# A change to a kernel

A Trainium2 kernel in raw Bass. Each change is traced through the code before it is run; then its result is given, and at the end why.

## The inputs

From the reference program:

~~~python
kernel_name = 'mk_seq_postln_d2_jaxref_r8_f0d519'
~~~

The reference program's inputs, by name, type and shape:

~~~text
L0_attn_x: float32 [4, 1024, 128]
L0_attn_in_proj_w: float32 [772, 128]
L0_attn_conv_w: float32 [512, 4]
L0_attn_conv_b: float32 [512]
L0_attn_dt_bias: float32 [4]
L0_attn_A_log: float32 [4]
L0_attn_D: float32 [4]
L0_attn_norm_w: float32 [256]
L0_attn_out_proj_w: float32 [128, 256]
L0_attn_gate_w: float32 [512, 128]
L0_attn_up_w: float32 [512, 128]
L0_attn_down_w: float32 [128, 512]
L0_attn_mixer_scale: float32 [128]
L0_attn_mlp_scale: float32 [128]
L0_ffn_W: float32 [8, 128, 128]
L0_ffn_b: float32 [8, 128]
L0_ffn_Wg: float32 [8, 128]
L0_ffn_bg: float32 [8]
L1_attn_ln_g: float32 [128]
L1_attn_ln_b: float32 [128]
L1_attn_w_qkv: float32 [128, 384]
L1_attn_b_qkv: float32 [384]
L1_attn_w_rel: float32 [8, 16]
L1_attn_w_out: float32 [128, 128]
L1_attn_b_out: float32 [128]
L1_ffn_w_gate: float32 [128, 8]
L1_ffn_c_fc: float32 [8, 128, 384]
L1_ffn_c_proj: float32 [8, 192, 128]
~~~

## The kernel

This version passes the check below. Parts that the changes do not touch are left out, as marked.

~~~python
from contextlib import ExitStack
import numpy as np
import concourse.bass as bass
from concourse import mybir
F32 = mybir.dt.float32
BF16 = mybir.dt.bfloat16
I32 = mybir.dt.int32
U32 = mybir.dt.uint32
ALU = mybir.AluOpType
ACT = mybir.ActivationFunctionType
AX = mybir.AxisListType
P = 128
# ... lines 13 to 15 left out
NT = L // P
HALF = L // 2
HT = NT // 2
D_INNER = 256
NSTATE = 128
SSM_HEADS = 4
SSM_DIM = D_INNER // SSM_HEADS
TAPS = 4
CONV_TILES = (D_INNER + 2 * NSTATE) // P
# ... lines 25 to 29 left out
HD = D // HEADS
QUAD = 4
# ... lines 32 to 37 left out
OWN_ROWS = len(PARTS) * HD
# ... lines 39 to 41 left out
VSTEP = HD + 1
# ... lines 43 to 57 left out
PROJECTED = [(0, n) for n in range(6)] + [(1, n) for n in range(6)]
CONVOLVED = [i for i, (H, n) in enumerate(PROJECTED) if n < CONV_TILES]
N_PROJ = len(PROJECTED)
N_CONV = len(CONVOLVED)
# ... lines 62 to 71 left out
TURN_NO = {kind_b: i for i, kind_b in enumerate(TURNS)}
# ... lines 73 to 82 left out
def build(nc, t):
    with ExitStack() as ctx:
        def sb(name, shape, dt=F32):
            return ctx.enter_context(nc.sbuf_tensor(name, shape, dt))
# ... lines 87 to 96 left out
        ident = sb("ident", [P, P])
        ident16 = sb("ident16", [P, P], BF16)
        ones = sb("ones", [P, P])
        ones16 = sb("ones16", [P, P], BF16)
        upto = sb("upto", [P, P])
        after = sb("after", [P, P])
# ... lines 103 to 106 left out
        w_in = sb("w_in", [P, 2 * D_INNER + 2 * NSTATE + SSM_HEADS])
        conv_w = sb("conv_w", [P, CONV_TILES, TAPS])
        conv_b = sb("conv_b", [P, CONV_TILES])
        dt_bias = sb("dt_bias", [P, SSM_HEADS])
        a_neg = sb("a_neg", [P, SSM_HEADS])
# ... lines 112 to 127 left out
        w_qkv = sb("w_qkv", [P, 3 * D])
        b_q = sb("b_q", [P, 1])
        b_k = sb("b_k", [P, 1])
        b_v = sb("b_v", [P, D])
        w_proj = sb("w_proj", [P, D])
        b_proj = sb("b_proj", [P, D])
        rel_own = sb("rel_own", [P, 1])
        rel_other = sb("rel_other", [P, 1])
        M_COLS, T_COLS = 16396, 14136
        space = sb("space", [P, M_COLS + T_COLS])
        M, T = space[:, 0:M_COLS], space[:, M_COLS:M_COLS + T_COLS]
        raw = M[:, 0:4108].rearrange("p (f n) -> p f n", f=CONV_TILES)
# ... lines 140 to 149 stand in the diff
        AQ = M[0:SCORE_ROWS + SHIFT_PARTS, 0:8192].bitcast(BF16).rearrange("p (h n) -> p h n", h=HEADS)
        BK = M[0:SCORE_ROWS + SHIFT_PARTS, 8192:16384].bitcast(BF16).rearrange("p (h n) -> p h n", h=HEADS)
        hidT = T[:, 0:4096].rearrange("p (f n) -> p f n", f=HID_TILES)
        junk = T[:, 0:1024].rearrange("p (t d) -> p t d", t=NT)
        x1n = T[:, 2048:3072].rearrange("p (t d) -> p t d", t=NT)
        silu_g = T[:, 4096:5120].rearrange("p (s n) -> p s n", s=2)
        g3T = T[0:3 * E, 5120:5632].bitcast(BF16)
        gT = T[0:E, 5632:6656]
        xs = T[:, 6656:8704].rearrange("p (s n) -> p s n", s=XS_SLOTS)
        qrest = T[:, 5632:6656]
        qf = T[:, 6656:7680]
        kf = T[:, 7680:8704]
# ... lines 162 to 190 left out
        mix_sq = sb("mix_sq", [P, NT])
        rstd_mix = sb("rstd_mix", [P, NT])
        ss = sb("ss", [P, NT])
        rstd3 = sb("rstd3", [P, NT])
        o_rec = sb("o_rec", [P, HT, QUAD])
        smax = sb("smax", [P, 2, 16])
        shift16 = sb("shift16", [P, SHIFT_PARTS, 16], BF16)
        shiftT = sb("shiftT", [SHIFT_PARTS * 16, P], BF16)
        dtz = sb("dtz", [P, NT, SSM_HEADS])
        dtu = sb("dtu", [P, NT, SSM_HEADS])
        dts = sb("dts", [P, NT, SSM_HEADS])
        dts2 = sb("dts2", [P, NT, SSM_HEADS])
# ... lines 203 to 209 stand in the diff
        hst = sb("hst", [P, 2, SSM_HEADS, SSM_DIM])
        hdec = sb("hdec", [P, SSM_HEADS, SSM_DIM])
        lg = sb("lg", [P, NT, E])
        sc = sb("sc", [P, NT, E])
        red = sb("red", [P, NT])
        top8 = sb("top8", [P, NT, 8])
        idx8 = sb("idx8", [P, NT, 8], U32)
        idxf = sb("idxf", [P, NT, 8])
        pick = sb("pick", [P, TOPK, NT, E])
        pw = sb("pw", [P, TOPK, NT, E])
        gsel = sb("gsel", [P, NT, E])
        grest = sb("grest", [P, NT, E])
# ... lines 222 to 236 left out
        def carve(cols):
            place[0] += cols
            assert place[0] <= M_COLS
            return M[:, place[0] - cols:place[0]]
# ... lines 241 to 247 left out
        place[0] = 0
        res = carve(B * NT * TOPK * D).rearrange("p (b t d) -> p b t d", b=B, t=NT)
        fin = carve(B * NT * D).rearrange("p (b t d) -> p b t d", b=B, t=NT)
        fin_mv = carve(4 * NT).rearrange("p (s t k) -> p s t k", s=2, t=NT)
        fin_var = carve(2 * NT).rearrange("p (s t) -> p s t", s=2)
        fin_rstd = carve(2 * NT).rearrange("p (s t) -> p s t", s=2)
        fin_shift = carve(2 * NT).rearrange("p (s t) -> p s t", s=2)
        ex_ids = sb("ex_ids", [P, 2, CAP_TILES], U32)
        ps = ctx.enter_context(nc.psum_tensor("ps", [P, 8, HALF], F32))
        def sem(name):
            return ctx.enter_context(nc.semaphore(name))
        S = type("Stages", (), {n: sem(n) for n in """
# ... lines 260 to 267 stand in the diff
            qk_psum v_psum q_ready k_ready q_part k_part q_rest k_rest v_ready rows_stored v_stored dve_step
            pos_back rows_back0 rows_back1 rows_back2 rows_back3 v_back0 v_back1
            s_psum s_max shift_hi shift_cut shiftT_psum shiftT_sb shift_stored shift_back
            st_psum p_ready pv_done pv_evac pvT_psum o_recip o_ready tbank_free
            oT_psum oT_sb proj_out res_bias x3_kept pick16_ready rank_psum slot_ready row_ids scattered rows_out
            """.split()})
        x_loaded = [sem(f"x_loaded{s}") for s in range(2)]
        v_back = S.v_back0, S.v_back1
        rows_back = S.rows_back0, S.rows_back1, S.rows_back2, S.rows_back3
        ex_loaded = [sem(f"ex_loaded{s}") for s in range(EX_SLOTS)]
        ex_tr, ex_xT_ready, ex_up, ex_silu_ready, ex_hid_ready, ex_down, ex_out_ready, ex_ids_ready, all_scattered = (
            sem(n) for n in "ex_tr ex_xT_ready ex_up ex_silu_ready ex_hid_ready ex_down ex_out_ready ex_ids_ready "
# ... lines 280 to 298 left out
        def bank(i):
            return ps[:, i, :]
        def tiles4(i):
            return ps[:, i, :].rearrange("p (t d) -> p t d", t=HT)
        def per_tile(ap):
            return ap.unsqueeze(2).to_broadcast([P, ap.shape[1], D])
# ... lines 305 to 311 left out
        TRB, STUB, SEGB, YB, OUTB = 0, 1, 2, 3, 4
        SB, STB, PVB, TB = 0, 4, 6, 7
        MIX_BANK = OUTB, YB
        def proj_bank(i):
            return OUTB if i % 2 == 0 else YB
# ... lines 317 to 330 left out
        ] + [(d_col[SSM_DIM * (h % 2):SSM_DIM * (h % 2 + 1), h // 2:h // 2 + 1], row(t["D"][h:h + 1], SSM_DIM))
             for h in range(SSM_HEADS)] + [
# ... lines 333 to 344 left out
        LAST_MAMBA = max(s for s, (m, p, q) in enumerate(SLOTS) if m is not None)
        @block.sync
        def _(sp):
# ... lines 348 to 362 left out
            sp.dma_start(expert_in.rearrange("(p c) d -> p c d", p=P),
                         blank[:].unsqueeze(1).to_broadcast([P, E * CAPACITY // P, ROW])).then_inc(S.zero_filled, 16)
# ... lines 365 to 367 left out
            def store_rows(b):
                for s in range(3):
                    sp.wait_ge(S.q_part, 3 * b + s + 1)
                    for n, (qp, kp) in enumerate(PARTS):
# ... lines 372 to 375 left out
                    for n, (qp, kp) in enumerate(PARTS):
# ... lines 377 to 386 left out
            def position_rows():
                sp.wait_ge(S.pos_stored, 2 * 16)
                for n, (qp, kp) in enumerate(PARTS):
                    lo = OWN_ROWS + HD * n
                    sp.dma_start(AQ[lo:lo + HD, :, :], pos_q_parts[qp].unsqueeze(1)
                                 .to_broadcast([HD, HEADS, L])).then_inc(S.pos_back, 16)
                    sp.dma_start(BK[lo:lo + HD, :, :], pos_k_parts[kp]).then_inc(S.pos_back, 16)
                sp.dma_start(BK[SCORE_ROWS:SCORE_ROWS + SHIFT_PARTS].rearrange("p h (r n) -> p (h r) n", n=P),
                             ones16[0:SHIFT_PARTS].unsqueeze(1).to_broadcast([SHIFT_PARTS, HEADS * NT, P])).then_inc(S.pos_back, 16)
            def values_of(b):
                sp.dma_start(v_now[:, b % 2].rearrange("p t n -> p (t n)"), v_rows[b]).then_inc(v_back[b % 2], 16)
            for s, (m, p, q) in enumerate(SLOTS):
# ... lines 399 to 401 left out
                if s == LAST_MAMBA + 1:
                    sp.wait_ge(S.x1_ready, 2 * B)
# ... lines 404 to 458 left out
        def _(pe):
            def transposes(src, dst, done, n=HT):
                for i in range(n):
                    last = nc.tensor.transpose(tile(dst, i), src(i), ident[:])
                last.then_inc(done, 1)
            def tile(a, n):
                return a[:, n * P:(n + 1) * P]
            def mm(out, lhsT, rhs, first=True, last=True):
                return nc.tensor.matmul(out, lhsT, rhs, start=first, stop=last)
            def turned(kind, b):
                return 2 * TURN_NO[kind, b]
            def input_turned(b):
                pe.wait_ge(S.in_norm, 2 * b + 2)
                if b >= 1:
                    pe.wait_ge(S.xdt_ready, NT * b)
                    pe.wait_ge(S.gm_ready, NT * b)
                    pe.wait_ge(S.btok_ready, NT * b)
                    pe.wait_ge(S.h_ready, NT * b)
                    pe.wait_ge(S.mix_var, 2 * b)
                for H, to in enumerate((TRB, STUB)):
                    transposes(lambda i: xin_n[:, H * HT + i, :], bank(to), S.in_T_psum)
# ... lines 480 to 486 stand in the diff
                last.then_inc(S.dt_psum, 1)
# ... lines 488 to 494 stand in the diff
                H, n = PROJECTED[i]
                pe.wait_ge(S.in_T, 2 * b + H + 1)
                if i >= 2:
                    pe.wait_ge(S.proj_used, N_PROJ * b + i - 1)
                elif b >= 1:
                    pe.wait_ge(S.x1_ready, 2 * b - 1 + i)
                mm(bank(proj_bank(i)), tile(w_in, (n + 2) % 6), xinT[:, half(H)]).then_inc(S.proj_psum, 1)
            def chunk_front(b, c):
                if c == 0:
                    pe.wait_ge(S.xbc_ready, N_CONV * b + CONV_TILES)
                if c == HT:
                    pe.wait_ge(S.xbc_ready, N_CONV * b + N_CONV)
                if c >= 1:
                    pe.wait_ge(S.xdt_ready, NT * b + c)
                    pe.wait_ge(S.gm_ready, NT * b + c)
                    pe.wait_ge(S.btok_ready, NT * b + c)
                for i, f in enumerate((0, 1, 2)):
                    nc.tensor.transpose(tile(bank(TRB), i), tile(xbc[:, f], c), ident[:])
                mm(tile(bank(TRB), 3), tile(xbc[:, 2], c), tile(xbc[:, 3], c)).then_inc(S.tr_psum, 1)
            def chunk_after(b, c):
                pe.wait_ge(S.aU_ready, NT * b + c + 1)
# ... lines 516 to 532 stand in the diff
                elif c % 2 == 0:
# ... lines 534 to 546 stand in the diff
                pe.wait_ge(S.sq_ready, HT * b + 2 * H + 2)
# ... lines 548 to 553 stand in the diff
                for i in range(HT):
                    n = H * HT + i
                    for j in range(2):
                        mm(tile(bank(MIX_BANK[H]), i), tile(zg[:, j], n), w_out[:, j], j == 0, j == 1)
                    for j in range(2):
                        last = mm(bank(STUB)[:, n:n + 1], tile(y1[:, j], n), ones[:, 0:1], j == 0, j == 1)
                last.then_inc(S.mix_psum, 1)
            def rows_turned_tail(b):
                pe.wait_ge(S.xs_ready, 2 * E * (b + 1))
                for H in range(2):
                    pe.wait_ge(S.normed, 6 * b + 4 + H + 1)
                    transposes(lambda i: xn[:, H * HT + i, :], bank(6 + H), S.xT_psum)
            def qkv(b):
                for i in range(2):
                    for H in range(2):
# ... lines 569 to 572 left out
                        mm(bank(((5, 6), (7, 5))[i][H]), tile(w_qkv, i), xnT[:, half(H)]).then_inc(S.qk_psum, 1)
                for H in range(2):
                    pe.wait_ge(*((S.q_ready, 2 * b + 2), (S.k_ready, 2 * b + 1))[H])
                    for i in range(HT):
                        last = mm(tile(bank(6 + H), i), tile(xnT, H * HT + i), w_qkv[:, 2 * D:3 * D])
# ... lines 578 to 584 left out
            def hidden(b, n):
# ... lines 586 to 594 left out
                mm(bank(mlp_bank(2 * n)), tile(w_gate, f), xnT[:, half(H)]).then_inc(S.mlp_psum, 1)
                if n >= 1:
                    pe.wait_ge(S.gate_silu, 2 * HID_TILES * b + n)
                mm(bank(mlp_bank(2 * n + 1)), tile(w_up, f), xnT[:, half(H)]).then_inc(S.mlp_psum, 1)
            def down(b, H):
                pe.wait_ge(S.late_ready, N_LATE)
                pe.wait_ge(S.hid_ready, 2 * HID_TILES * b + 2 * HID_TILES - 1 + H)
                for i in range(HT):
                    for f in range(HID_TILES):
                        last = mm(tile(bank(5 + H), i), tile(hidT[:, f], H * HT + i), w_down[:, f], f == 0, f == HID_TILES - 1)
                last.then_inc(S.down_psum, 1)
            def rows_turned_moe(b):
                pe.wait_ge(S.hid_ready, 2 * HID_TILES * (b + 1))
                for H, to in enumerate((7, 5)):
                    pe.wait_ge(S.normed, 6 * b + H + 1)
                    transposes(lambda i: x2[:, H * HT + i, :], bank(to), S.xT_psum)
            def route(to, w):
                for i in range(NT):
                    last = mm(bank(to)[:, E * i:E * i + E], tile(xnT, i), w[:])
# ... lines 614 to 618 left out
            def gates_turned(b):
                pe.wait_ge(S.gsel_ready, b + 1)
                for n in range(NT):
                    last = nc.tensor.transpose(bank((7, 5)[n // HT])[0:E, (n % HT) * P:(n % HT + 1) * P], gsel[:, n, :], ident[:])
# ... lines 623 to 628 left out
            def gate_rows(b, k):
# ... lines 630 to 633 left out
                elif k == 1:
# ... lines 635 to 637 left out
                mm(bank(6 + k % 2), pick_rows[:, e, :], g3T[:, half(H)]).then_inc(S.gate_rows, 1)
            def expert_sum(b, k):
                H, e = k // E, k % E
                if e == 0:
# ... lines 642 to 645 left out
                    for i in range(HT):
                        mm(tile(bank(5), i), gT[:, (H * HT + i) * P:(H * HT + i + 1) * P], b_exp[:], i == 0, False)
# ... lines 648 to 650 left out
                for i in range(HT):
                    last = mm(tile(bank(5), i), tile(xs[:, k % XS_SLOTS], i), w_exp[:, e, :], False,
# ... lines 653 to 656 left out
            for m, p, q in SLOTS:
# ... lines 658 to 670 left out
                if p is not None:
                    pe.wait_ge(S.w_late, LATE_LOADED)
                    rows_turned_mlp(p)
                for n in range(2 * HID_TILES):
                    if p is not None:
                        hidden(p, n)
                    if m is not None:
                        project(m, 4 + n)
                if p is not None:
                    down(p, 0)
                    down(p, 1)
                if m is not None:
# ... lines 683 to 694 stand in the diff
                            chunk_after(m, c + 1)
# ... lines 696 to 703 stand in the diff
                        if c == 1:
                            route0(p)
                        if c == HT - 1:
                            gates_turned(p)
                        if c >= HT:
                            for k in range(4 * (c - HT), 4 * (c - HT) + 4):
                                expert_sum(p, k)
                if m is not None:
                    mix_out(m, 1)
            def score_matmul(pair, kh):
                N, i = pair // 16, pair % 16
                b, n = N // HALVES, N % HALVES
# ... lines 716 to 721 left out
                mm(bank(b0 + kh), AQ[0:SCORE_ROWS, head, q0:q0 + P], BK[0:SCORE_ROWS, head, half(kh)]).then_inc(S.s_psum, 1)
# ... lines 723 to 733 left out
            def weight_matmul(unit):
# ... lines 735 to 740 left out
                mm(bank(STB + unit % 2), BK[:, head, kt * P:(kt + 1) * P], AQ[:, head, half(N % 2)]).then_inc(S.st_psum, 1)
            def pv_burst(step):
# ... lines 743 to 749 left out
                for g in range(QUAD):
                    lo = VSTEP * (QUAD * (n // 2) + g)
                    last = mm(bank(PVB)[32 * g:32 * g + 32, :], v_now[:, b % 2, kt, lo:lo + 32],
# ... lines 753 to 761 left out
            def heads_projected(b, H, to):
                pe.wait_ge(S.oT_sb, 2 * b + H + 1)
                for i in range(HT):
                    last = mm(tile(bank(to), i), tile(xnT, H * HT + i), w_proj[:])
# ... lines 766 to 772 left out
            def rank_sums(b, to):
                pe.wait_ge(S.pick16_ready, b + 1)
                m = pick16[:].rearrange("p t e -> p (t e)")
                mm(bank(to)[:, 0:NT * E], before16[:], m)
                mm(bank(to)[:, NT * E:2 * NT * E], ones16[:], m).then_inc(S.rank_psum, 1)
# ... lines 778 to 802 left out
            pe.wait_ge(S.x1_ready, 2 * B)
# ... lines 804 to 847 left out
            def rows_turned(e):
# ... lines 849 to 851 left out
                for i in range(CAP_TILES):
                    last = nc.tensor.transpose(tile(bank(7 * (e % 2)), i), ex_in[:, e % EX_SLOTS, i, 0:D], ident[:])
                last.then_inc(ex_tr, 1)
            def up(e, j):
# ... lines 856 to 859 left out
                for k in range(2):
                    last = mm(bank(1 + 2 * j + k)[0:FFH], cfc[:, e % EX_SLOTS, k * D_GATE + j * FFH:k * D_GATE + (j + 1) * FFH],
                              ex_xT[:, e % 2])
                last.then_inc(ex_up, 1)
            def down1(e):
# ... lines 865 to 868 left out
                for i in range(CAP_TILES):
                    for j in range(2):
                        last = mm(tile(bank(5 + s), i), ex_hid[0:FFH, s, j, i * P:(i + 1) * P], cproj[:, e % EX_SLOTS, j],
# ... lines 872 to 884 left out
        def _(act):
# ... lines 886 to 890 left out
            def xnT_free(kind, b):
# ... lines 892 to 897 left out
                elif kind == "mlp":
                    act.wait_ge(S.mlp_psum, 4 * HID_TILES * (b + 1))
                elif kind == "moe":
# ... lines 901 to 911 left out
                act.wait_ge(x_loaded[b % 2], 16 * (b // 2) + 16)
                if b >= 1:
                    act.wait_ge(S.in_T_psum, 2 * b)
                    act.wait_ge(S.in_norm, 2 * b)
                squares(xin[:, b % 2], ss_in, S.ss1, xin_n)
            def mixed_squares(b, H):
                act.wait_ge(S.x1_ready, 2 * b + H + 1)
                if b == 0:
                    act.wait_ge(S.parts_cut, 6)
                else:
                    act.wait_ge(S.down_psum, 2 * b)
                    act.wait_ge(S.rstd3_ok, 2 * b - 1 + H)
# ... lines 924 to 931 stand in the diff
            def step_exp(b):
                act.wait_ge(S.dt_abs, b + 1)
                nc.scalar.activation(dtu[:], dts[:], ACT.Exp, scale=-1.0).then_inc(S.dt_u, 1)
            def decays(b):
# ... lines 936 to 942 stand in the diff
                lo = H * HALF
                if i == 0 and b >= 1:
                    act.wait_ge(S.mix_psum, 2 * b)
                    act.wait_ge(S.conv_done, N_CONV * b)
                act.wait_ge(S.proj_psum, N_PROJ * b + i + 1)
                if n < CONV_TILES:
                    nc.scalar.activation(raw[:, n, TAPS - 1 + lo:TAPS - 1 + lo + HALF], bank(proj_bank(i)), ACT.Copy)\
                        .then_inc(S.proj_used, 1)
                else:
                    nc.scalar.activation(zg[:, n - CONV_TILES, half(H)], bank(proj_bank(i)), ACT.Silu).then_inc(S.proj_used, 1)
            def tap(b, j):
                H, f = PROJECTED[CONVOLVED[j]]
                if j == 0:
# ... lines 956 to 962 stand in the diff
                                     scale=conv_w[:, f, 0:1], bias=conv_b[:, f:f + 1]).then_inc(S.tap0, 1)
            def silu_conv(b, j):
                H, f = PROJECTED[CONVOLVED[j]]
                act.wait_ge(S.conv_done, N_CONV * b + j + 1)
                nc.scalar.activation(xbc[:, f, half(H)], xbc[:, f, half(H)], ACT.Silu).then_inc(S.xbc_ready, 1)
            def evac_queries(b):
                for H in range(2):
                    act.wait_ge(S.qk_psum, 4 * b + H + 1)
                    nc.scalar.activation(qf[:, half(H)], bank(5 + H), ACT.Identity,
                                         scale=float(HD) ** -0.5, bias=b_q[:]).then_inc(S.q_ready, 1)
            def cut_part(b, s):
                if s == 0:
# ... lines 975 to 986 left out
            def route_exp(nth):
                act.wait_ge(S.route_shift, 2 * nth + 2)
                nc.scalar.activation(sc[:], lg[:], ACT.Exp).then_inc(S.route_exp, 1)
            def evac_gates(b):
                act.wait_ge(S.gT_psum, b + 1)
                for H in range(2):
                    last = nc.scalar.activation(gT[:, half(H)], bank((7, 5)[H])[0:E], ACT.Copy)
                last.then_inc(S.gT_sb, 1)
            def chunk_copy(b, c):
                act.wait_ge(S.tr_psum, NT * b + c + 1)
                act.wait_ge(S.gm_ready, NT * b + c + 1)
                if c >= 2:
                    act.wait_ge(S.stu_psum, (NT - 1) * b + c - 1)
# ... lines 1000 to 1010 stand in the diff
                nc.scalar.activation(y1[:, :, own2], zg[:, :, own2], ACT.Square, scale=float(D_INNER) ** -0.5).then_inc(S.sq_ready, 1)
            input_squares(0)
            act.wait_ge(S.w_early, EARLY_LOADED)
            nc.scalar.activation(a_neg[:], a_neg[:], ACT.Exp).then_inc(S.a_exp, 1)
            act.wait_ge(S.prepared, 1)
            for m, p, q in SLOTS:
                if m is not None:
                    evac_input(m)
                if p is not None:
                    mixed_squares(p, 1)
                if m is not None:
                    step_exp(m)
# ... lines 1023 to 1038 left out
                for n in range(2 * HID_TILES):
                    if p is not None:
                        gate_silu(p, n)
                    if m is not None:
                        evac_projection(m, 4 + n)
                        if 4 + n in CONVOLVED:
                            tap(m, CONVOLVED.index(4 + n))
                        if n >= 1:
                            silu_conv(m, n - 1)
                    if q is not None and n in (1, 3):
                        cut_part(q, (n + 1) // 2)
                if m is not None:
# ... lines 1051 to 1066 stand in the diff
                        if c == 0:
                            evac_T("moe", p, (7, 5))
                        if c == 2:
                            route_exp(p)
                        if c == HT - 1:
                            evac_gates(p)
                    if m is not None and m + 1 < B and c == HT + 1:
                        input_squares(m + 1)
                if m is not None:
                    gated_squares(m, HT - 1)
                    mixed_squares(m, 0)
            def evac_pv(N):
                act.wait_ge(S.pv_done, NT * (N + 1))
# ... lines 1080 to 1115 left out
            for unit in range(32 * HALVES * B):
# ... lines 1117 to 1122 left out
                nc.scalar.activation(prob[:, QUAD * (step % PROB_SETS) + unit % QUAD, :], bank(STB + unit % 2), ACT.Exp)\
# ... lines 1124 to 1169 left out
        def _(pool):
# ... lines 1171 to 1175 left out
            const(g.memset(ident[:], 0.0))
            const(g.memset(upto[:], 1.0))
            const(g.memset(after[:], 1.0))
            const(g.memset(before16[:], 1.0))
            const(g.memset(ident16[:], 0.0))
            const(g.memset(ones[:], 1.0))
# ... lines 1182 to 1187 left out
            const(g.affine_select(out=ident[:], in_=ident[:], compare_op=ALU.not_equal, fill=1.0, **sel))
            const(g.affine_select(out=ident16[:], in_=ident16[:], compare_op=ALU.not_equal, fill=1.0, **sel))
            const(g.affine_select(out=after[:], in_=after[:], compare_op=ALU.is_gt, fill=0.0, **sel))
            flip = dict(channel_multiplier=-1, pattern=[[1, P]], base=0)
            const(g.affine_select(out=upto[:], in_=upto[:], compare_op=ALU.is_ge, fill=0.0, **flip))
# ... lines 1193 to 1210 left out
                if b >= 1:
                    pool.wait_ge(S.in_norm, 2 * b)
                inverse_root(ss_in[:], RMS_EPS, rstd_in[:], S.ss1, NT * b + NT, S.rstd_in_ok, b + 1)
            def mix_root(b, H):
                if b >= 1:
                    pool.wait_ge(S.x1_ready, 2 * b - 1 + H)
                inverse_root(mix_sq[:, own(H)], 1e-5, rstd_mix[:, own(H)], S.mix_var, 2 * b + H + 1, S.mix_rstd, 2 * b + H + 1)
            def mlp_root(b, H):
                if b >= 1:
                    pool.wait_ge(S.xn3, 2 * b - 1 + H)
                inverse_root(ss[:, own(H)], RMS_EPS, rstd3[:, own(H)], S.ss3, NT * b + HT * (H + 1), S.rstd3_ok, 2 * b + H + 1)
            def norm_root(kind, nth, H):
# ... lines 1223 to 1231 stand in the diff
                                av[:, c].unsqueeze(2).to_broadcast([P, SSM_HEADS, P]), ALU.mult).then_inc(S.aU_ready, 1)
            def chunk_decays(b, c):
                pool.wait_ge(S.decay_exp, b + 1)
                pool.wait_ge(S.xdt_ready, NT * b + c + 1)
                if c >= 2:
                    pool.wait_ge(S.stu_psum, (NT - 1) * b + c - 1)
                g.tensor_tensor(xw[:, c % 2], xdt[:, c % 2],
                                decay[:, 0, c].unsqueeze(2).to_broadcast([P, SSM_HEADS, SSM_DIM]),
                                ALU.mult).then_inc(S.xw_ready, 1)
                pool.wait_ge(S.h_ready, NT * b + c + 1)
                g.tensor_tensor(hdec[:], hst[:, c % 2],
                                decay[:, 1, c].unsqueeze(2).to_broadcast([P, SSM_HEADS, SSM_DIM]),
                                ALU.mult).then_inc(S.hdec_ready, 1)
            def skip_rows(b):
                pool.wait_ge(S.x1_ready, 2 * b + 2)
# ... lines 1247 to 1251 left out
            for m, p, q in SLOTS:
                if p is not None:
                    mlp_root(p, 1)
                if m is not None:
                    decays_so_far(m, 0)
                    decays_so_far(m, 1)
                    if m >= 1:
                        pool.wait_ge(S.y_psum, NT * m)
                    g.memset(hst[:, 0], 0.0).then_inc(S.h_ready, 1)
# ... lines 1261 to 1283 left out
            def bias_rows(b):
                pool.wait_ge(S.normed, 6 * b + 6)
                g.tensor_tensor(kept(b), kept(b), b_proj[:].unsqueeze(1).to_broadcast([P, NT, D]), ALU.add).then_inc(S.res_bias, 1)
# ... lines 1287 to 1328 left out
        def _(dve):
# ... lines 1330 to 1357 left out
            def late_preparations():
# ... lines 1359 to 1363 left out
                v.tensor_tensor(w_down[:], w_down[:], mlp_row[:].unsqueeze(1).to_broadcast([P, HID_TILES, D]), ALU.mult)\
# ... lines 1365 to 1392 left out
            def route_logits(nth, at, bias):
                dve.wait_ge(S.route_psum, nth + 1)
                src = bank(at)[:, 0:NT * E].rearrange("p (t e) -> p t e", t=NT)
                if bias is not None:
                    v.tensor_tensor(lg[:], src, bias[:].unsqueeze(1).to_broadcast([P, NT, E]), ALU.add).then_inc(S.route_shift, 1)
# ... lines 1398 to 1400 left out
            def route_shift(nth):
                mine.link(v.tensor_reduce(red[:], lg[:], AX.X, ALU.max))
                v.tensor_tensor(lg[:], lg[:], red[:].unsqueeze(2).to_broadcast([P, NT, E]), ALU.subtract).then_inc(S.route_shift, 1)
            def route_shares(nth):
# ... lines 1405 to 1407 left out
                mine.link(v.tensor_tensor(lg[:], sc[:], red[:].unsqueeze(2).to_broadcast([P, NT, E]), ALU.mult))
# ... lines 1409 to 1416 left out
            def route_picks():
                mine.link(v.tensor_copy(idxf[:], idx8[:]))
                for k in range(TOPK):
                    last = mine.mark(v.tensor_tensor(pick[:, k], iota_e[:].unsqueeze(1).to_broadcast([P, NT, E]),
                                                     idxf[:, :, k:k + 1].to_broadcast([P, NT, E]), ALU.is_equal))
# ... lines 1422 to 1429 left out
            def step_sizes(b):
                dve.wait_ge(S.dt_psum, b + 1)
                if b >= 1:
                    dve.wait_ge(S.cum_psum, b)
                    dve.wait_ge(S.aU_ready, NT * b)
                mine.link(v.tensor_tensor(dtz[:], bank(SEGB)[:, 0:32].rearrange("p (t h) -> p t h", t=NT),
                                          dt_bias[:].unsqueeze(1).to_broadcast([P, NT, SSM_HEADS]), ALU.add))
# ... lines 1437 to 1448 left out
                v.tensor_tensor(av[:], dt[:], a_neg[:].unsqueeze(1).to_broadcast([P, NT, SSM_HEADS]), ALU.mult)\
                    .then_inc(S.a_ready, 1)
            def convolve(b, j):
                H, f = PROJECTED[CONVOLVED[j]]
                dve.wait_ge(S.tap0, N_CONV * b + j + 1)
                lo = H * HALF
                out = xbc[:, f, lo:lo + HALF]
                for k in range(1, TAPS):
                    ins = v.scalar_tensor_tensor(out, raw[:, f, lo + k:lo + k + HALF], conv_w[:, f, k:k + 1], out,
# ... lines 1458 to 1462 left out
            def chunk_inputs(b, c):
                dve.wait_ge(S.tr_psum, NT * b + c + 1)
                if c >= 2:
                    dve.wait_ge(S.y_psum, NT * b + c - 1)
                    dve.wait_ge(S.xw_ready, (NT - 1) * b + c - 1)
                elif b >= 1:
                    dve.wait_ge(S.y_psum, NT * b)
                v.tensor_tensor(xdt[:, c % 2], bank(TRB)[:, 0:D_INNER].rearrange("p (h d) -> p h d", h=SSM_HEADS),
                                dt[:, c].unsqueeze(2).to_broadcast([P, SSM_HEADS, SSM_DIM]), ALU.mult)\
                    .then_inc(S.xdt_ready, 1)
                v.tensor_tensor(Gm[:, c % 2], bank(TRB)[:, 3 * P:4 * P], upto[:], ALU.mult).then_inc(S.gm_ready, 1)
            def chunk_carry(b, c):
                dve.wait_ge(S.hdec_ready, (NT - 1) * b + c + 1)
                dve.wait_ge(S.stu_psum, (NT - 1) * b + c + 1)
# ... lines 1477 to 1492 stand in the diff
                if pair == 0:
                    dve.wait_ge(S.xbc_ready, N_CONV * b + N_CONV)
                    dve.wait_ge(S.proj_used, N_PROJ * b + N_PROJ)
                cols = slice(2 * P * pair, 2 * P * pair + 2 * P)
                for j in range(2):
                    v.scalar_tensor_tensor(y1[:, j, cols], xbc[:, j, cols], d_col[:, j:j + 1],
                                           bank(YB)[:, 2 * P * j:2 * P * j + 2 * P], ALU.mult, ALU.add).then_inc(S.y_used, 1)
                dve.wait_ge(S.y_used, NT * b + 2 * pair + 2)
                v.tensor_tensor(zg[:, :, cols], zg[:, :, cols], y1[:, :, cols], ALU.mult).then_inc(S.gated, 1)
            def mix_variance(b, H):
                dve.wait_ge(S.mix_psum, 2 * b + H + 1)
                v.tensor_copy(mix_sq[:, own(H)], bank(STUB)[:, H * HT:H * HT + HT]).then_inc(S.mix_var, 1)
            def mix_norm(b, H):
                dve.wait_ge(S.mix_rstd, 2 * b + H + 1)
# ... lines 1507 to 1509 left out
                for i in range(HT):
# ... lines 1511 to 1515 left out
                    else:
                        ins.then_inc(S.x1_ready, 1)
# ... lines 1518 to 1533 left out
            def gate_parts(b):
                for k in range(TOPK):
                    last = mine.mark(v.tensor_tensor(pw[:, k], pick[:, k], top8[:, :, k:k + 1].to_broadcast([P, NT, E]), ALU.mult))
# ... lines 1537 to 1572 left out
            def evac_values(b, H):
# ... lines 1574 to 1578 left out
                v.tensor_tensor(out, tiles4(6 + H).rearrange("p t (h d) -> p t h d", h=HEADS),
                                b_v[:].rearrange("p (h d) -> p h d", h=HEADS).unsqueeze(1)
                                .to_broadcast([P, HT, HEADS, HD]), ALU.add).then_inc(S.v_ready, 1)
# ... lines 1582 to 1590 left out
            for m, p, q in SLOTS:
# ... lines 1592 to 1607 left out
                if m is not None:
                    convolve(m, 2)
                if q is not None:
                    for H in range(2):
                        evac_values(q, H)
                    cut_rest(q, 0)
                for n in range(2 * HID_TILES):
                    if m is not None and n in (0, 3, 4, 5, 6):
                        convolve(m, 3 if n == 0 else n + 1)
                    if p is not None:
                        hidden(p, n)
                    if q is not None and n == 2:
                        cut_rest(q, 1)
# ... lines 1621 to 1627 stand in the diff
                if m == 0:
# ... lines 1629 to 1640 stand in the diff
                    if p is not None:
                        if c == 0:
                            for H in range(2):
                                normalise(xa, x2, H, 0, 6 * p + H)
                        if c == 1:
                            route_logits(p, 6, b_route0)
                            route_shift(p)
                        if c == 2:
                            route_shares(p)
                            route_best(range(NT))
                        if c == HT - 1:
                            route_which(range(NT))
                            route_picks()
                            gate_parts(p)
                            evac_parts(p)
                        if c >= HT:
                            for k in range(4 * (c - HT), 4 * (c - HT) + 4):
# ... lines 1658 to 1665 stand in the diff
                        mix_norm(m, 0)
                if p is not None:
                    expert_added(p, 1)
                if p is not None:
                    for H in range(2):
                        expert_norm(p, H)
                if m is not None:
                    mix_variance(m, 1)
                    mix_norm(m, 1)
            def pair_max(pair):
                N, i = pair // 16, pair % 16
                dve.wait_ge(S.s_psum, 2 * pair + 2)
# ... lines 1678 to 1693 left out
            def outputs(N):
# ... lines 1695 to 1703 left out
                v.tensor_tensor(out, o4[:, :, :, 0:HD], o_rec[:].unsqueeze(3).to_broadcast([P, HT, QUAD, HD]),
# ... lines 1705 to 1890 left out
~~~

## The check

Each version is built for the chip and then run in the instruction-level simulator with its race detector on. The run must end, and the outputs must be finite and agree with the reference within bounds. A version can fail by a data race, a semaphore race, a deadlock, NaN or inf, wrong values, a read of memory that it has not written, or a refusal by the build. The simulator fills memory that was never written with NaN and refuses most reads of bytes that still belong to an earlier tile.

## Change 1, to the kernel above

~~~diff
--- before.py
+++ after.py
@@ -140,10 +140,10 @@
         y1 = raw[:, 0:2, TAPS - 1:TAPS - 1 + L]
         xbc = M[:, 4108:8204].rearrange("p (f n) -> p f n", f=CONV_TILES)
         zg = M[:, 8204:10252].rearrange("p (j n) -> p j n", j=2)
-        xinT = M[:, 10252:11276]
-        EL = M[:, 10252:12300].rearrange("p (s k h n) -> p s k h n", s=2, k=2, h=SSM_HEADS)
+        EL = M[:, 10252:11276].rearrange("p (s h n) -> p s h n", s=2, h=SSM_HEADS)
+        ytok = M[:, 11276:11788].rearrange("p (s h n) -> p s h n", s=2, h=SSM_HEADS)
         Wm = M[:, 12300:13324].rearrange("p (s h n) -> p s h n", s=2, h=SSM_HEADS)
-        Cs = M[:, 13324:14348].rearrange("p (s h n) -> p s h n", s=2, h=SSM_HEADS)
+        xinT = M[:, 13324:14348]
         xdt = M[:, 14348:14860].rearrange("p (s h n) -> p s h n", s=2, h=SSM_HEADS)
         xw = M[:, 14860:15372].rearrange("p (s h n) -> p s h n", s=2, h=SSM_HEADS)
         xin_n = M[:, 15372:16396].rearrange("p (t d) -> p t d", t=NT)
@@ -203,7 +203,7 @@
         dtp = sb("dtp", [P, NT, SSM_HEADS])
         dt = sb("dt", [P, NT, SSM_HEADS])
         av = sb("av", [P, NT, SSM_HEADS])
-        decay = sb("decay", [P, 2, NT, SSM_HEADS])
+        decay = sb("decay", [P, 3, NT, SSM_HEADS])
         aU = sb("aU", [P, 2, SSM_HEADS, P])
         Gm = sb("Gm", [P, 2, P])
         btok = sb("btok", [P, 2, NSTATE])
@@ -260,8 +260,8 @@
             consts prep prepared a_exp w_early w_late late_ready pos_loaded pos_stored parts_cut zero_rows zero_filled v_blank
             ss1 rstd_in_ok in_norm in_T_psum in_T dt_psum dt_abs dt_u a_ready cum_psum decay_exp
             proj_psum proj_used tap0 conv_done xbc_ready
-            aU_ready tr_psum xdt_ready btok_ready gm_ready seg_psum l_ready cs_ready w_ready
-            y_psum stu_psum h_ready hdec_ready xw_ready y_used gated sq_ready mix_psum mix_var mix_rstd x1_ready
+            aU_ready tr_psum xdt_ready btok_ready gm_ready seg_psum l_ready yt_ready w_ready
+            y_psum stu_psum yi_psum h_ready hdec_ready xw_ready y_used gated sq_ready mix_psum mix_var mix_rstd x1_ready
             ss3 rstd3_ok xn3 xT_psum xnT_ready mlp_psum gate_silu hid_ready down_psum res_sum skip_sum
             ln_var ln_rstd eps_added normed route_psum route_shift route_exp
             gsel_ready g3_ready gT_psum gT_sb g3T_psum g3T_sb gate_rows xs_ready xs_used moe_added
@@ -480,7 +480,7 @@
             def step_sizes(b):
                 pe.wait_ge(S.in_T, 2 * b + 2)
                 if b >= 1:
-                    pe.wait_ge(S.l_ready, 2 * NT * b)
+                    pe.wait_ge(S.l_ready, NT * b)
                 for i in range(NT):
                     last = mm(bank(SEGB)[:, SSM_HEADS * i:SSM_HEADS * i + SSM_HEADS], tile(xinT, i),
                               w_in[:, 768:768 + SSM_HEADS])
@@ -488,7 +488,7 @@
             def decay_sums(b):
                 pe.wait_ge(S.a_ready, b + 1)
                 a32 = av[:].rearrange("p c h -> p (c h)")
-                for i, m in enumerate((after, ones)):
+                for i, m in enumerate((after, ones, upto)):
                     last = mm(bank(SEGB)[:, 32 * i:32 * i + 32], m[:], a32)
                 last.then_inc(S.cum_psum, 1)
             def project(b, i):
@@ -516,17 +516,22 @@
                 if c == 0:
                     pe.wait_ge(S.decay_exp, b + 1)
                 else:
-                    pe.wait_ge(S.l_ready, 2 * (NT * b + c))
+                    pe.wait_ge(S.l_ready, NT * b + c)
                 mm(bank(SEGB), after[:], aU[:, c % 2].rearrange("p h n -> p (h n)")).then_inc(S.seg_psum, 1)
-            def chunk_spread(b, c):
-                pe.wait_ge(S.l_ready, 2 * (NT * b + c) + 1)
-                mm(bank(SEGB), ones[:], aU[:, c % 2].rearrange("p h n -> p (h n)")).then_inc(S.seg_psum, 1)
             def chunk_state(b, c):
                 pe.wait_ge(S.xw_ready, (NT - 1) * b + c + 1)
                 pe.wait_ge(S.btok_ready, NT * b + c + 1)
                 pe.wait_ge(S.h_ready, NT * b + c + 1)
                 mm(bank(STUB)[:, 0:D_INNER], btok[:, c % 2], xw[:, c % 2].rearrange("p h d -> p (h d)"))\
                     .then_inc(S.stu_psum, 1)
+            def chunk_carried(b, c):
+                pe.wait_ge(S.h_ready, NT * b + c + 1)
+                if b + c > 0:
+                    pe.wait_ge(S.yt_ready, NT * b + c)
+                if c == 0 and b >= 1:
+                    pe.wait_ge(S.mix_var, 2 * b)
+                mm(bank(STUB)[:, D_INNER:2 * D_INNER], tile(xbc[:, 3], c), hst[:, c % 2].rearrange("p h d -> p (h d)"))\
+                    .then_inc(S.yi_psum, 1)
             def chunk_out(b, c):
                 if c == 0:
                     pe.wait_ge(S.proj_used, N_PROJ * b + N_PROJ)
@@ -534,13 +539,12 @@
                     pe.wait_ge(S.y_used, NT * b + c)
                 pe.wait_ge(S.xdt_ready, NT * b + c + 1)
                 pe.wait_ge(S.w_ready, NT * b + c + 1)
-                pe.wait_ge(S.cs_ready, NT * b + c + 1)
-                pe.wait_ge(S.h_ready, NT * b + c + 1)
-                for h in range(SSM_HEADS):
-                    lo = SSM_DIM * (h % 2)
-                    out = tile(bank(YB), 2 * (h // 2) + c % 2)[lo:lo + SSM_DIM]
-                    mm(out, xdt[:, c % 2, h], Wm[:, c % 2, h], True, False)
-                    last = mm(out, hst[:, c % 2, h], Cs[:, c % 2, h], False, True)
+                pe.wait_ge(S.yt_ready, NT * b + c + 1)
+                for j in range(2):
+                    out = tile(bank(YB), 2 * j + c % 2)
+                    for h in range(2):
+                        mm(out[SSM_DIM * h:SSM_DIM * h + SSM_DIM], xdt[:, c % 2, 2 * j + h], Wm[:, c % 2, 2 * j + h], True, False)
+                    last = mm(out, ytok[:, c % 2, 2 * j:2 * j + 2].rearrange("p h d -> p (h d)"), ident[:], False, True)
                 last.then_inc(S.y_psum, 1)
             def mix_out(b, H):
                 pe.wait_ge(S.gated, HT * b + 2 * H + 2)
@@ -548,6 +552,7 @@
                 if H == 0:
                     pe.wait_ge(S.late_ready, N_LATE)
                     pe.wait_ge(S.h_ready, NT * b + NT)
+                    pe.wait_ge(S.yt_ready, NT * b + NT)
                 else:
                     pe.wait_ge(S.y_used, NT * b + NT)
                     pe.wait_ge(S.mix_var, 2 * b + 1)
@@ -683,12 +688,12 @@
                     decay_sums(m)
                     chunk_front(m, 0)
                     chunk_after(m, 0)
-                    chunk_spread(m, 0)
                 for c in range(NT):
                     if p is not None and c == HT:
                         gate_rows(p, 0)
                         gate_rows(p, 1)
                     if m is not None:
+                        chunk_carried(m, c)
                         if c < NT - 1:
                             chunk_state(m, c)
                             chunk_front(m, c + 1)
@@ -696,8 +701,6 @@
                         else:
                             mix_out(m, 0)
                         chunk_out(m, c)
-                        if c < NT - 1:
-                            chunk_spread(m, c + 1)
                     if p is not None:
                         if c == 0:
                             rows_turned_moe(p)
@@ -924,8 +927,7 @@
                 squares(x1[:, own(H)], ss[:, own(H)], S.ss3, junk[:, own(H)])
             def evac_input(b):
                 if b >= 1:
-                    act.wait_ge(S.w_ready, NT * b)
-                    act.wait_ge(S.cs_ready, NT * b)
+                    act.wait_ge(S.proj_psum, N_PROJ * b)
                 for H, at in enumerate((TRB, STUB)):
                     act.wait_ge(S.in_T_psum, 2 * b + H + 1)
                     nc.scalar.activation(xinT[:, half(H)], bank(at), ACT.Copy).then_inc(S.in_T, 1)
@@ -936,7 +938,8 @@
                 act.wait_ge(S.cum_psum, b + 1)
                 if b >= 1:
                     act.wait_ge(S.hdec_ready, (NT - 1) * b)
-                nc.scalar.activation(decay[:].rearrange("p s c h -> p (s c h)"), bank(SEGB)[:, 0:64], ACT.Exp)\
+                    act.wait_ge(S.yt_ready, NT * b)
+                nc.scalar.activation(decay[:].rearrange("p s c h -> p (s c h)"), bank(SEGB)[:, 0:96], ACT.Exp)\
                     .then_inc(S.decay_exp, 1)
             def evac_projection(b, i):
                 H, n = PROJECTED[i]
@@ -956,7 +959,7 @@
                     act.wait_ge(S.consts, N_CONSTS)
                     if b >= 1:
                         act.wait_ge(S.y_used, NT * b)
-                        act.wait_ge(S.cs_ready, NT * b)
+                        act.wait_ge(S.yi_psum, NT * b)
                         act.wait_ge(S.tr_psum, NT * b)
                 act.wait_ge(S.proj_used, N_PROJ * b + CONVOLVED[j] + 1)
                 nc.scalar.activation(xbc[:, f, half(H)], raw[:, f, H * HALF:(H + 1) * HALF], ACT.Identity,
@@ -1000,11 +1003,11 @@
                 elif b >= 1:
                     act.wait_ge(S.stu_psum, (NT - 1) * b)
                 nc.scalar.activation(btok[:, c % 2], bank(TRB)[:, 2 * P:3 * P], ACT.Copy).then_inc(S.btok_ready, 1)
-            def chunk_exp(b, c, k):
-                act.wait_ge(S.seg_psum, 2 * (NT * b + c) + k + 1)
+            def chunk_exp(b, c):
+                act.wait_ge(S.seg_psum, NT * b + c + 1)
                 if c >= 2:
-                    act.wait_ge(*((S.w_ready, NT * b + c - 1), (S.cs_ready, NT * b + c - 1))[k])
-                nc.scalar.activation(EL[:, c % 2, k].rearrange("p h n -> p (h n)"), bank(SEGB), ACT.Exp).then_inc(S.l_ready, 1)
+                    act.wait_ge(S.w_ready, NT * b + c - 1)
+                nc.scalar.activation(EL[:, c % 2].rearrange("p h n -> p (h n)"), bank(SEGB), ACT.Exp).then_inc(S.l_ready, 1)
             def gated_squares(b, pair):
                 act.wait_ge(S.gated, HT * b + pair + 1)
                 own2 = slice(2 * P * pair, 2 * P * pair + 2 * P)
@@ -1051,16 +1054,14 @@
                     silu_conv(m, N_CONV - 1)
                     decays(m)
                     chunk_copy(m, 0)
-                    chunk_exp(m, 0, 0)
-                    chunk_exp(m, 0, 1)
+                    chunk_exp(m, 0)
                     if m == 0:
                         act.wait_ge(S.w_late, LATE_LOADED)
                         nc.scalar.activation(pick_rows[:].rearrange("k e n -> k (e n)"), pick_in, ACT.Copy).then_inc(S.late_ready, 1)
                 for c in range(NT):
                     if m is not None and c < NT - 1:
                         chunk_copy(m, c + 1)
-                        chunk_exp(m, c + 1, 0)
-                        chunk_exp(m, c + 1, 1)
+                        chunk_exp(m, c + 1)
                     if m is not None and c in (2, 4, 6):
                         gated_squares(m, c // 2 - 1)
                     if p is not None:
@@ -1223,9 +1224,9 @@
                 inverse_root(mv[:, kind, own(H), 1], LN_EPS, rstd[:, kind, own(H)], S.ln_var, nth + 1, S.ln_rstd, nth + 1)
             def decays_so_far(b, c):
                 if c >= 2:
-                    pool.wait_ge(S.seg_psum, 2 * (NT * b + c) - 2)
+                    pool.wait_ge(S.seg_psum, NT * b + c - 1)
                 elif b >= 1:
-                    pool.wait_ge(S.seg_psum, 2 * NT * b)
+                    pool.wait_ge(S.seg_psum, NT * b)
                 if c == 0:
                     pool.wait_ge(S.a_ready, b + 1)
                 g.tensor_tensor(aU[:, c % 2], upto[:].unsqueeze(1).to_broadcast([P, SSM_HEADS, P]),
@@ -1477,16 +1478,20 @@
                 v.tensor_tensor(hst[:, (c + 1) % 2].rearrange("p h d -> p (h d)"), hdec[:].rearrange("p h d -> p (h d)"),
                                 bank(STUB)[:, 0:D_INNER], ALU.add).then_inc(S.h_ready, 1)
             def chunk_weights(b, c):
-                dve.wait_ge(S.l_ready, 2 * (NT * b + c) + 1)
+                dve.wait_ge(S.l_ready, NT * b + c + 1)
                 dve.wait_ge(S.gm_ready, NT * b + c + 1)
-                v.tensor_tensor(Wm[:, c % 2], EL[:, c % 2, 0], Gm[:, c % 2].unsqueeze(1).to_broadcast([P, SSM_HEADS, P]),
+                v.tensor_tensor(Wm[:, c % 2], EL[:, c % 2], Gm[:, c % 2].unsqueeze(1).to_broadcast([P, SSM_HEADS, P]),
                                 ALU.mult).then_inc(S.w_ready, 1)
-            def chunk_outer(b, c):
-                dve.wait_ge(S.l_ready, 2 * (NT * b + c) + 2)
-                if c == HT:
-                    dve.wait_ge(S.xbc_ready, N_CONV * b + N_CONV)
-                v.tensor_tensor(Cs[:, c % 2], xbc[:, 3, c * P:(c + 1) * P].unsqueeze(1).to_broadcast([P, SSM_HEADS, P]),
-                                EL[:, c % 2, 1], ALU.mult).then_inc(S.cs_ready, 1)
+            def chunk_scaled(b, c):
+                dve.wait_ge(S.yi_psum, NT * b + c + 1)
+                if c == 0:
+                    dve.wait_ge(S.decay_exp, b + 1)
+                if c >= 2:
+                    dve.wait_ge(S.y_psum, NT * b + c - 1)
+                elif b >= 1:
+                    dve.wait_ge(S.y_psum, NT * b)
+                v.tensor_tensor(ytok[:, c % 2], bank(STUB)[:, D_INNER:2 * D_INNER].rearrange("p (h d) -> p h d", h=SSM_HEADS),
+                                decay[:, 2, c].unsqueeze(2).to_broadcast([P, SSM_HEADS, SSM_DIM]), ALU.mult).then_inc(S.yt_ready, 1)
             def gate(b, pair):
                 dve.wait_ge(S.w_late, LATE_LOADED)
                 dve.wait_ge(S.y_psum, NT * b + 2 * pair + 2)
@@ -1621,7 +1626,6 @@
                 if m is not None:
                     chunk_inputs(m, 0)
                     chunk_weights(m, 0)
-                    chunk_outer(m, 0)
                 if p is not None:
                     for H in range(2):
                         skip_sum(p, H)
@@ -1629,12 +1633,12 @@
                     late_preparations()
                 for c in range(NT):
                     if m is not None and c < NT - 1:
+                        chunk_carry(m, c)
+                        chunk_scaled(m, c)
                         chunk_inputs(m, c + 1)
-                        chunk_carry(m, c)
                         chunk_weights(m, c + 1)
-                        if c < HT:
-                            chunk_outer(m, c + 1)
                     if m is not None and c == NT - 1:
+                        chunk_scaled(m, c)
                         mix_variance(m, 0)
                     if m == 0:
                         position_parts(c)
@@ -1658,8 +1662,6 @@
                                 expert_inputs(p, k)
                                 if k == E + 1:
                                     expert_added(p, 0)
-                    if m is not None and HT <= c < NT - 1:
-                        chunk_outer(m, c + 1)
                     if m is not None and c % 2 == 1:
                         gate(m, c // 2)
                     if m is not None and c == NT - 1:
~~~

### Trace

1. The hunks, in order:
   - M layout: EL shrinks to 10252:11276, ytok is new at 11276:11788, xinT moves to 13324:14348, and Cs goes.
   - `decay` grows from 2 to 3 planes.
   - Semaphores: cs_ready goes, yt_ready and yi_psum come.
   - PE `step_sizes` waits l_ready NT*b, and `decay_sums` adds an `upto` sum in SEGB 64:96.
   - `chunk_after` has a new l_ready count, and chunk_spread is gone.
   - `chunk_carried` writes STUB 256:512.
   - `chunk_out` uses one ytok/ident matmul per j.
   - `mix_out` gains a yt_ready wait, and the PE loop is re-ordered.
   - ACT: new waits in evac_input, decays and tap; chunk_exp runs once per chunk.
   - Pool: new seg_psum counts.
   - DVE: chunk_scaled replaces chunk_outer, and chunk_carry moves ahead of chunk_inputs.

2. Shapes. The 32-column sums with 4 heads give NT=8, HT=4. `decay` holds 3*8*4=96 values per partition, matching `bank(SEGB)[:, 0:96]`. EL is 2*4*128=1024 columns and ytok 2*4*64=512, both matching. Wm starts at 12300, so ytok's end at 11788 is clear, and xinT ends where xdt begins. SBUF growth is 128 bytes per partition. The semaphore count rises by one; the printed stage list has about 127 names.

3. Is the mathematics kept? `upto` is 1 where column minus partition is at least 0, so `upto.T @ av` at row i sums av for k<=i. The removed `ones.T @ aU` gave that inclusive sum at column n. `chunk_carried` computes xbc3.T @ hst, that is [token, (h d)], and the scale `decay[:, 2, c]` is per token and head. The ident matmul yields [(h d), token], with rows 0-63 for head 2j and 64-127 for head 2j+1, matching the two Wm outputs. The values agree.

4. Do the accumulation bits hold? For each j, h=0 starts on partitions 0-63 and h=1 on 64-127. The Trainium skill's PSUM page says a first matmul clears the bank only on quadrants it writes, so h=1 leaves h=0's bits set. The 128-row matmul with start False then finds its 128 columns set in all four quadrants and adds. For j=1 the clearing removes j=0's bits after its group has ended, and the data stays. In STUB, `chunk_state` clears the bits over 256:512 but not the data, and nothing accumulates there. This closes.

5. Can PE write STUB while DVE reads it? This is a bank matter, so disjoint columns are no excuse.
   - c=0: carried(0) needs h_ready 8b+1, then state(0) follows. DVE runs carry(0) first, waiting `stu_psum` 7b+1, so scaled(0) reads after state(0) has finished. The yi_psum wait alone would not give that; the DVE program order does.
   - c=3: carried(3) waits h_ready 8b+4 (carry(2) done) and yt_ready 8b+3 (scaled(2) done). Then state(3), carry(3), scaled(3).
   - c=7: there is no state; carried(7) precedes scaled(7). mix_out(0) waits `S.yt_ready, NT * b + NT` before writing STUB, and mix_variance waits mix_psum. mix_out(1) waits mix_var 2b+1.
   - Next b: input_turned waits mix_var 2b, which follows mix_psum and so yt_ready 8b. ACT's read of STUB ends with in_T, waited for in step_sizes.
   The bank is exclusive throughout.

6. hst after the move: carry(c) now precedes chunk_inputs(c+1), so its y_psum wait no longer guards hst. Carry(c) writes hst[(c+1)%2], last read on PE by carried(c-1). Its stu_psum wait covers state(c), issued after that matmul; the TensorE page states that matmuls complete in program order. Pool's read for hdec(c-1) is covered by hdec_ready 7b+c+1. The memset at m>=1 waits y_psum 8m, after carried(6) and carried(7); carried(7) also waited h_ready 8m, so the two increment sources stay ordered.

7. Buffers that lost waits.
   - Wm: weights(c+1) still follows chunk_inputs(c+1), which waits y_psum 8b+c, so chunk_out(c-1) is done.
   - ytok: scaled(c) waits y_psum 8b+c-1 for c>=2, that is chunk_out(c-2). For b>=1 and c=0 or 1 it waits 8b.
   - EL: exp(c) waits w_ready 8b+c-1, that is weights(c-2). For c=0 in a later b, seg_psum 8b+1 comes from PE after chunk_out(b-1,7) waited for w_ready 8b. That closes the cross-batch case.
   - xinT: written after in_T_psum 2b+H+1; those transposes come after the previous batch's mix_var, hence after its projections. EL no longer shares these bytes.
   - decay: yt_ready 8b and hdec_ready 7b cover scaled and hdec. The xw reader was waited for in state(6), before cum_psum.
   - xbc: tap waits yi_psum 8b, tr_psum 8b and y_used 8b.

8. Does carried read xbc's second half before it exists? carried(4) follows chunk_front(4), issued in trip c=3 after xbc_ready N_CONV*b+N_CONV. carried(0) follows chunk_front(0) likewise. Both are written by then.

9. SEGB and aU. chunk_after(c) waits l_ready 8b+c, so exp(c-1) has read the bank; c=0 waits decay_exp. step_sizes waits 8b. For aU[c%2], Pool waits seg_psum 8b+c-1, exactly chunk_after(c-2). At c=2 this is 8b+1. The counts agree.

10. Is there a cycle? In trip c, PE does carried(c) (needs carry(c-1), scaled(c-1)), state(c) (needs Pool's xw from inputs(c)), front(c+1), after(c+1), out(c). DVE does carry(c), scaled(c), inputs(c+1), weights(c+1). scaled(c) needs chunk_out(c-2); inputs(c+1) needs front(c+1) and chunk_out(c-1). chunk_out(c) needs scaled(c) and weights(c), both before any DVE wait on it. ACT's exp(c+1) needs after(c+1) and, for c >= 1, weights(c-1). At c=7 mix_out(0) needs gates 0 and 1, done at c=1 and 3, and scaled(7) needs y_psum 8b+6. No edge turns back.

11. Other users of M's moved columns are partly left out. The printed position rows come after x1_ready 2*B, which follows all mamba reads. Operands are legal: chunk_scaled has one PSUM input on VectorE, and the new matmuls write 256, 128 and 32 fp32 columns, each inside one bank.

12. Forecast: a pass. The riskiest new access is scaled(c) reading STUB 256:512 beside chunk_state's write; `dve.wait_ge(S.stu_psum, (NT - 1) * b + c + 1)` in the preceding chunk_carry closes it. A residual doubt is the omitted aliases in M.

Verdict before the run: it passes the check (chance of passing: 88 in 100).

### Result

The version passed the check. It also gave the right result on a Trainium2 chip.

## Why change 1 passed

A near version failed with a data race:

~~~text
PsumBankConflict: PSUM bank conflict (core 0): DVE READ(ps) and the earlier PE WRITE(ps) both use PSUM bank 1, partitions 0-31, and nothing orders them: the earlier instruction is PE instruction #38 and engine DVE is only synchronized with PE instructions through #37.
Prior Instruction I-503 :  PE Matmult wait:S[h_ready]>=1 out=[dt.float32@ps_set+768:[[4096, 128], [1, 256]]] in=[dt.float32@hst_set:[[512, 128], [1, 256]], dt.float32@space_set+7180:[[30532, 128], [1, 128]]] start_tensor_calc=True stop_tensor_calc=True tile_size=(128, 128) tile_position=(0, 0)  update:S[yi_psum]++1
[cut]
~~~

From that version to this one:

~~~diff
--- before.py
+++ after.py
@@ -523,10 +523,12 @@
                 pe.wait_ge(S.btok_ready, NT * b + c + 1)
                 pe.wait_ge(S.h_ready, NT * b + c + 1)
-                if b + c > 0:
-                    pe.wait_ge(S.yt_ready, NT * b + c)
                 mm(bank(STUB)[:, 0:D_INNER], btok[:, c % 2], xw[:, c % 2].rearrange("p h d -> p (h d)"))\
                     .then_inc(S.stu_psum, 1)
             def chunk_carried(b, c):
                 pe.wait_ge(S.h_ready, NT * b + c + 1)
+                if b + c > 0:
+                    pe.wait_ge(S.yt_ready, NT * b + c)
+                if c == 0 and b >= 1:
+                    pe.wait_ge(S.mix_var, 2 * b)
                 mm(bank(STUB)[:, D_INNER:2 * D_INNER], tile(xbc[:, 3], c), hst[:, c % 2].rearrange("p h d -> p (h d)"))\
                     .then_inc(S.yi_psum, 1)
@@ -692,8 +694,7 @@
                         gate_rows(p, 1)
                     if m is not None:
+                        chunk_carried(m, c)
                         if c < NT - 1:
                             chunk_state(m, c)
-                        chunk_carried(m, c)
-                        if c < NT - 1:
                             chunk_front(m, c + 1)
                             chunk_after(m, c + 1)
~~~

The tightest place is STUB, PSUM bank 1. PE writes columns 256:512 in `chunk_carried` and 0:256 in `chunk_state`, while DVE reads both halves. The deciding rule is the Trainium skill's PSUM page: a TensorE write and a VectorE read of one bank and quadrant must be ordered, even on disjoint columns.

Here `chunk_carried(m, c)` is issued before `chunk_state(m, c)`. TensorE matmuls complete in program order, so `dve.wait_ge(S.stu_psum, (NT - 1) * b + c + 1)` in `chunk_carry` covers both writes before DVE reads `bank(STUB)[:, 0:D_INNER]`. `chunk_scaled` follows on DVE. The next `chunk_carried` waits for h_ready and yt_ready, so both reads are over.

The near version issued `chunk_carried` after `chunk_state`. The message shows PE #38, writing `ps_set+768` (bank 1, column 256) and updating yi_psum, with DVE synchronized only through #37. The DVE instruction is cut off; likely it is the add in `chunk_carry(0, 0)`, released by `chunk_state`'s increment while the carried matmul could still write. Moving the call puts that write under the stu_psum wait. With the new order, the yt_ready wait stands in `chunk_carried`, the first writer of each trip. That order without the moved wait was not run.

The trace in hindsight. The forecast was right. Step 5 decided it: it listed carried(c), then state(c), then `chunk_carry` and `chunk_scaled`, with the right counts 7b+1, 8b+4 and 8b+3. It argued only that `chunk_scaled` reads after `chunk_state`, and step 12 repeated "scaled(c) reading STUB 256:512 beside chunk_state's write". The pair likely hit in the near version, `chunk_carry`'s read beside `chunk_carried`'s write, was never tested by name, though the same stu_psum line closes it. One number is off: step 2's "about 127 names" is 125. The other recounted values hold. Step 11 left the omitted aliases in M open; the pass shows no fault from them in the simulator, and the chip run gave the right result.

To carry over. When two engines share a PSUM bank at disjoint columns and a matmul into it is added, check that each reader's own wait, or one its engine has already passed, can be met only once the last matmul issued into that bank before the read is complete, as by an increment on that matmul or on a later one (for c < 7 `chunk_scaled` relies on the stu_psum wait in `chunk_carry`, not on its own yi_psum wait), and that waits for all its readers stand before the first writer of the next round.
